# A change to a kernel

A Trainium2 kernel in raw Bass. Each change is traced through the code before it is run; then its result is given, and at the end why.

## The inputs

From the reference program:

~~~python
kernel_name = 'mk_perceiver_d1_seqx_r4_138c11'
~~~

The reference program's inputs, by name, type and shape:

~~~text
x: float32 [32, 64, 256]
ctx_1024: float32 [32, 1601, 256]
L0_xattn_Wq: float32 [256, 256]
L0_xattn_bq: float32 [256]
L0_xattn_Wk: float32 [256, 256]
L0_xattn_bk: float32 [256]
L0_xattn_Wv: float32 [256, 256]
L0_xattn_bv: float32 [256]
L0_xattn_Wp: float32 [256, 256]
L0_xattn_bp: float32 [256]
L0_attn_attn_circuit_params: float32 [16, 16]
L0_attn_ffn_circuit_params: float32 [16]
L0_attn_w1: float32 [1024, 16]
L0_attn_b1: float32 [1024]
L0_attn_w2: float32 [256, 1024]
L0_attn_b2: float32 [256]
L0_attn_gamma1: float32 [256]
L0_attn_beta1: float32 [256]
L0_attn_gamma2: float32 [256]
L0_attn_beta2: float32 [256]
L0_ffn_sg: float32 [704, 256]
L0_ffn_su: float32 [704, 256]
L0_ffn_sd: float32 [256, 704]
L0_ffn_rg: float32 [7, 704, 256]
L0_ffn_ru: float32 [7, 704, 256]
L0_ffn_rd: float32 [7, 256, 704]
L0_ffn_wr: float32 [7, 256]
L0_ffn_rb: float32 [7]
~~~

## The kernel

This version passes the check below. Parts that the changes do not touch are left out, as marked.

~~~python
import numpy as np
from contextlib import ExitStack
import concourse.bass as bass
from concourse import mybir
F32 = mybir.dt.float32
F32R = mybir.dt.float32r
ALU = mybir.AluOpType
ACT = mybir.ActivationFunctionType
AX = mybir.AxisListType
P = 128
B, SQ, D = 32, 64, 256
SK = 1601
H, HD = 16, 16
NC = D // P
PAIRS = H // 2
QK = 4
KQ = 402
SKP = QK * KQ
KLAST = SK - (QK - 1) * KQ
KT = -(-SK // P)
KTL = SK - (KT - 1) * P
TG = -(-KT // 4)
NT = B * SQ // P
# ... lines 24 to 29 stand in the diff
FC = FF // P
E, EI = 7, 704
EC = -(-EI // P)
NEXP = E + 1
TOK = B * SQ
GT = 4
NG = NT // GT
TWO_PI_PARTS = (6.28125, 1.93500518798828125e-3, 3.0199159819567e-7)
ROUND = 12582912.0
def rows_keys(t):
    return P if t < KT - 1 else KTL
def project_queries(nc, x, wq, bq, ident, q_scr):
    with ExitStack() as ctx:
        sb = lambda n, s, d=F32: ctx.enter_context(nc.sbuf_tensor(n, s, d))
        sem = lambda n: ctx.enter_context(nc.semaphore(n))
        x_sb = sb("q_x", [P, NT, D])
        wq_sb = sb("q_wq", [P, NC, D])
        bq_sb = sb("q_bq", [P, NC])
        id_sb = sb("q_id", [P, P])
# ... lines 49 to 53 left out
        xT = sb("q_xT", [P, NC, TOK])
        qT = sb("q_qT", [P, 2, 512])
        q_hi = sb("q_hi", [P, NC, TOK], F32R)
        q_lo = sb("q_lo", [P, NC, TOK], F32R)
        ps_t = ctx.enter_context(nc.psum_tensor("q_pst", [P, 2, 512], F32))
        ps_q = ctx.enter_context(nc.psum_tensor("q_psq", [P, 2, 512], F32))
        w_loaded, x_loaded, stored = sem("q_w_loaded"), sem("q_x_loaded"), sem("q_stored")
        stat_done, aggr_done, var_done, pow_set, pow_done, norm_done = (
            sem("q_stat"), sem("q_aggr"), sem("q_var"), sem("q_pset"), sem("q_pow"), sem("q_norm"))
        t_filled, t_copied, q_filled, q_biased, q_split = (
            sem("q_tf"), sem("q_tc"), sem("q_qf"), sem("q_qb"), sem("q_split"))
        block = ctx.enter_context(nc.Block())
        @block.sync
        def _(sp):
            sp.dma_start(x_sb[:], x.rearrange("t p d -> p t d")).then_inc(x_loaded, 16)
            sp.dma_start(wq_sb[:], wq).then_inc(w_loaded, 16)
# ... lines 70 to 77 stand in the diff
            nc.gpsimd.memset(expo[:], -0.5).then_inc(pow_set, 1)
            pool.wait_ge(pow_set, 1)
            pool.wait_ge(var_done, 1)
            nc.gpsimd.tensor_tensor(out=rstd[:], in0=vare[:], in1=expo[:], op=ALU.pow).then_inc(pow_done, 1)
        @block.vector
        def _(dve):
            dve.wait_ge(x_loaded, 16)
            for t in range(NT):
                nc.vector.bn_stats(out=stats[:, t, :], in_=x_sb[:, t, :]).then_inc(stat_done, 1)
            for t in range(NT):
                dve.wait_ge(stat_done, t + 1)
                nc.vector.bn_aggr(out=mv[:, t, :], in_=stats[:, t, :]).then_inc(aggr_done, 1)
            dve.wait_ge(aggr_done, NT)
            nc.vector.tensor_scalar(vare[:], mv[:, :, 1], EPS, None, ALU.add).then_inc(var_done, 1)
            dve.wait_ge(pow_done, 1)
            for t in range(NT):
                nc.vector.tensor_scalar(x_sb[:, t, :], x_sb[:, t, :], mv[:, t, 0:1], rstd[:, t:t + 1],
                                        ALU.subtract, ALU.mult).then_inc(norm_done, 1)
            for i in range(NC * NG):
# ... lines 97 to 100 left out
                nc.vector.tensor_scalar(qT[:, i % 2, :], ps_q[:, i % 2, :], bq_sb[:, m:m + 1], SCALE,
                                        ALU.add, ALU.mult).then_inc(q_biased, 1)
                dve.wait_ge(q_biased, i + 1)
                hi = q_hi[:, m, g * 512:(g + 1) * 512]
                nc.vector.tensor_copy(hi, qT[:, i % 2, :]).then_inc(q_split, 1)
                dve.wait_ge(q_split, 2 * i + 1)
                nc.vector.tensor_tensor(q_lo[:, m, g * 512:(g + 1) * 512], qT[:, i % 2, :], hi.bitcast(F32),
# ... lines 108 to 115 left out
        def _(pe):
            pe.wait_ge(w_loaded, 48)
            for g in range(NG):
                for k in range(NC):
# ... lines 120 to 123 left out
                    for j in range(GT):
                        mm = nc.tensor.transpose(ps_t[:, i % 2, j * P:(j + 1) * P],
                                                 x_sb[:, GT * g + j, k * P:(k + 1) * P], id_sb[:])
                    mm.then_inc(t_filled, 1)
            for g in range(NG):
                pe.wait_ge(t_copied, NC * (g + 1))
                for m in range(NC):
                    i = g * NC + m
                    if i >= 2:
                        pe.wait_ge(q_biased, i - 1)
                    for k in range(NC):
                        mm = nc.tensor.matmul(ps_q[:, i % 2, :], wq_sb[:, k, m * P:(m + 1) * P],
                                              xT[:, k, g * 512:(g + 1) * 512], start=(k == 0), stop=(k == NC - 1))
                    mm.then_inc(q_filled, 1)
def cross_attention(nc, ctxT, x, q_scr, wk, bk, wv, bv, wp, rows, ident, sel4, hmask, x1_scr):
    with ExitStack() as ctx:
        sb = lambda n, s, d=F32: ctx.enter_context(nc.sbuf_tensor(n, s, d))
        ps = lambda n, s: ctx.enter_context(nc.psum_tensor(n, s, F32))
# ... lines 142 to 148 stand in the diff
        w_raw = probs[:, 0, 0:2 * NC * D].rearrange("p (w k d) -> p w k d", w=2, k=NC)
        w_hi, w_lo = sb("a_whi", [P, 2, NC, D], F32R), sb("a_wlo", [P, 2, NC, D], F32R)
# ... lines 151 to 159 stand in the diff
        nmax = sb("a_nmax", [P, 2, PAIRS])
        esum = sb("a_esum", [P, 2, PAIRS, 2])
        rsum, rinv = sb("a_rsum", [P, PAIRS]), sb("a_rinv", [P, PAIRS])
        o_head = sb("a_oh", [P, PAIRS, HD])
        oT = sb("a_oT", [P, 2, P])
# ... lines 165 to 170 stand in the diff
        t_filled, t_copied_act, t_copied_dve = sem("a_tf"), sem("a_tca"), sem("a_tcd")
        o_filled, o_copied = sem("a_of"), sem("a_oc")
        sum_filled, sum_step, head_ready, hT_filled, hT_copied = (
            sem("a_suf"), sem("a_sus"), sem("a_hr"), sem("a_htf"), sem("a_htc"))
        y_filled, y_biased, x1_ready, x1_free = sem("a_yf"), sem("a_yb"), sem("a_x1r"), sem("a_x1f")
# ... lines 176 to 201 stand in the diff
            with sp.Fori(1, NT - 1) as it:
                body(it, False, False)
            body(NT - 1, False, True)
            sp.wait_ge(x1_ready, NT - 1)
            sp.dma_start(x_t[:], x[NT - 1]).then_inc(x_loaded, 16)
            sp.wait_ge(x1_ready, NT)
            sp.dma_start(x1_scr[NT - 1], x1_t[:]).then_inc(x1_free, 16)
            sp.wait_ge(x1_free, 16 * NT + 1)
        @block.gpsimd
        def _(pool):
            def split_ctx(n, s):
                pool.wait_ge(ctx_loaded, 16 * n + 16)
                nc.gpsimd.tensor_tensor(out=tick[:], in0=tick[:], in1=tick[:], op=ALU.mult).then_inc(ticked, 1)
                nc.gpsimd.tensor_copy(c_hi[:, s], raw[:]).then_inc(ctx_hi_done, 1)
                pool.wait_ge(ctx_hi_done, n + 1)
# ... lines 217 to 232 stand in the diff
            nc.gpsimd.tensor_copy(w_hi[:], w_raw).then_inc(w_split, 1)
            pool.wait_ge(w_split, 1)
            nc.gpsimd.tensor_tensor(out=w_lo[:], in0=w_raw, in1=w_hi[:].bitcast(F32), op=ALU.subtract).then_inc(w_split, 1)
            split_ctx(0, 0)
            spread_queries(0, 0)
            split_ctx(1, 1)
            def body(it, first, last):
                for b in range(2):
                    n = 2 * it + b
                    if not (last and b == 1):
                        if not (first and b == 0):
                            pool.wait_ge(s_filled, PAIRS * n)
                        spread_queries(n + 1, (b + 1) % 2)
                    if not last:
                        pool.wait_ge(kv_filled, STEPS * (n + 1))
# ... lines 248 to 253 left out
        def _(act):
# ... lines 255 to 257 left out
            def exponentials(g, b, p):
                act.wait_ge(max_ready, g + 1)
                pr = probs[:, p % 2, :].rearrange("p (b k) -> p b k", b=QK)
                bias = nmax[:, b, p:p + 1]
                nc.scalar.activation(pr[:, 0:QK - 1, :], ps_s[:, 0:QK - 1, 0:KQ], ACT.Exp, bias=bias,
                                     accum_out=esum[:, b, p, 0:1])
                nc.scalar.activation(pr[:, QK - 1, 0:KLAST], ps_s[:, QK - 1, 0:KLAST], ACT.Exp, bias=bias,
# ... lines 265 to 268 left out
            def body(it, first, last):
                for b in range(2):
                    for p in range(PAIRS):
                        g = PAIRS * (2 * it + b) + p
                        start = first and b == 0 and p == 0
# ... lines 274 to 277 left out
                        if not start:
                            copy_out(g - 1, b if p > 0 else 1 - b, (p - 1) % PAIRS)
            body(0, True, False)
            with act.Fori(1, NT - 1) as it:
                body(it, False, False)
            body(NT - 1, False, True)
            g = PAIRS * B - 1
            copy_tiles(g, 0)
            copy_tiles(g, 1)
            copy_out(g, 1, PAIRS - 1)
        @block.vector
        def _(dve):
            def row_max(g, b, p):
                dve.wait_ge(s_filled, g + 1)
# ... lines 292 to 306 stand in the diff
                        nc.vector.tensor_copy(v_sb[0:KTL, slot, t, :], ps_k[0:KTL, 0:D]).then_inc(kv_copied, 1)
            def copy_tiles(g, i):
                dve.wait_ge(t_filled, TG * g + i + 1)
                if i < TG - 1:
                    nc.vector.tensor_copy(pT[:, 4 * i:4 * i + 4, :], ps_t[:, i % 2, :].rearrange("p (t q) -> p t q", q=P)).then_inc(t_copied_dve, 1)
                else:
                    nc.vector.tensor_copy(pT[0:KTL, KT - 1, :], ps_t[0:KTL, i % 2, 0:P]).then_inc(t_copied_dve, 1)
            def normalise(n, b):
                dve.wait_ge(probs_ready, PAIRS * (n + 1))
                nc.vector.tensor_tensor(rsum[:], esum[:, b, :, 0], esum[:, b, :, 1], ALU.add).then_inc(sum_step, 1)
                dve.wait_ge(sum_step, 2 * n + 1)
                nc.vector.reciprocal(rinv[:], rsum[:]).then_inc(sum_step, 1)
                dve.wait_ge(sum_step, 2 * n + 2)
                dve.wait_ge(sum_filled, n + 1)
                for e in range(2):
                    r = slice(SQ * e, SQ * (e + 1))
                    last = nc.vector.tensor_tensor(
                        o_head[r, :, :], ps_k[r, 0:D].rearrange("p (j e d) -> p j e d", e=2, d=HD)[:, :, e, :],
                        rinv[r, :].unsqueeze(2).to_broadcast([SQ, PAIRS, HD]), ALU.mult)
                last.then_inc(head_ready, 1)
            def copy_heads(n, b):
                dve.wait_ge(hT_filled, n + 1)
                for e in range(2):
                    last = nc.vector.tensor_scalar(oT[:, e, SQ * b:SQ * (b + 1)], ps_k[:, SQ * e:SQ * (e + 1)],
                                                   bv_sb[:, e:e + 1], None, ALU.add)
                last.then_inc(hT_copied, 1)
            def residual(t):
                dve.wait_ge(y_filled, t + 1)
                nc.vector.tensor_tensor(y_t[:], ps_k[:, 0:D], bp_sb[:], ALU.add).then_inc(y_biased, 1)
                dve.wait_ge(y_biased, t + 1)
                dve.wait_ge(x_loaded, 16 * (t + 1))
                dve.wait_ge(x1_free, 16 * t + 1)
                nc.vector.tensor_tensor(x1_t[:], y_t[:], x_t[:], ALU.add).then_inc(x1_ready, 1)
            nc.vector.memset(x1_t[:], 0.0).then_inc(x1_free, 1)
            dve.wait_ge(const_loaded, 16 * 9)
            for s in range(STEPS):
                copy_step(0, 0, s)
            def body(it, first, last):
                for b in range(2):
                    n = 2 * it + b
                    ahead = not (last and b == 1)
                    behind = not (first and b == 0)
# ... lines 349 to 361 stand in the diff
                            copy_heads(n - 1, 1 - b)
                        if behind and p == 5 and b == 0:
                            residual(it - 1)
            body(0, True, False)
            with dve.Fori(1, NT - 1) as it:
                body(it, False, False)
            body(NT - 1, False, True)
            copy_tiles(PAIRS * B - 1, 2)
            copy_tiles(PAIRS * B - 1, 3)
            normalise(B - 1, 1)
            copy_heads(B - 1, 1)
            residual(NT - 1)
        @block.tensor
        def _(pe):
            def three(out, a, b, start, stop):
                nc.tensor.matmul(out, a[0], b[0], start=start, stop=False)
                nc.tensor.matmul(out, a[0], b[1], start=False, stop=False)
                return nc.tensor.matmul(out, a[1], b[0], start=False, stop=stop)
# ... lines 380 to 403 stand in the diff
                    r = rows_keys(t)
                    mm = nc.tensor.transpose(ps_t[0:r, i % 2, (t % 4) * P:(t % 4 + 1) * P],
                                             probs[:, p % 2, t * P:t * P + r], id_sb[:])
                mm.then_inc(t_filled, 1)
            def weigh(b, p, i):
                for t in range(4 * i, min(4 * i + 4, KT)):
                    r, c = rows_keys(t), 32 * (t % 4)
                    mm = nc.tensor.matmul(ps_o[c:c + 32, 0:P], v_sb[0:r, b, t, 32 * p:32 * p + 32], pT[0:r, t, :],
                                          start=(t < 4), stop=(t + 4 >= KT))
                return mm
            def sum_parts(n, b):
                pe.wait_ge(o_copied, PAIRS * (n + 1))
                for p in range(PAIRS):
                    mm = nc.tensor.matmul(ps_k[:, 32 * p:32 * p + 32], o_part[:, b, p, :], sel_sb[:], start=True, stop=True)
                mm.then_inc(sum_filled, 1)
            def turn_heads(n):
                pe.wait_ge(head_ready, n + 1)
                nc.tensor.transpose(ps_k[:, 0:P], o_head[:].rearrange("p j d -> p (j d)"), id_sb[:]).then_inc(hT_filled, 1)
            def project_out(t):
                pe.wait_ge(hT_copied, 2 * t + 2)
                for e in range(2):
                    mm = nc.tensor.matmul(ps_k[:, 0:D], oT[:, e, :], wp_sb[:, e, :], start=(e == 0), stop=(e == 1))
                mm.then_inc(y_filled, 1)
            def slot_tail(g, p, b, n, slot, steps):
                if g is not None:
                    if not isinstance(g, int) or g > 0:
                        pe.wait_ge(t_copied_dve, 2 * g)
                    turn(p, 0)
                    turn(p, 1)
                if steps:
                    step(n, slot, steps[0])
                if g is not None:
                    pe.wait_ge(t_copied_act, 2 * g + 1)
                    if not isinstance(g, int) or g > 0:
                        pe.wait_ge(o_copied, g)
                    weigh(b, p, 0)
                    turn(p, 2)
                    pe.wait_ge(t_copied_act, 2 * g + 2)
                    weigh(b, p, 1)
                    turn(p, 3)
                if len(steps) > 1:
                    step(n, slot, steps[1])
                if g is not None:
                    pe.wait_ge(t_copied_dve, 2 * g + 2)
                    weigh(b, p, 2)
                    weigh(b, p, 3).then_inc(o_filled, 1)
            pe.wait_ge(const_loaded, 16 * 9)
            pe.wait_ge(w_split, 2)
            pe.wait_ge(ctx_split, 1)
            for s in range(STEPS):
                step(0, 0, s)
            def body(it, first, last):
                for b in range(2):
                    n = 2 * it + b
                    ahead = not (last and b == 1)
                    behind = not (first and b == 0)
                    pe.wait_ge(bd_ready, n + 1)
                    pe.wait_ge(kv_copied, STEPS * (n + 1))
                    if ahead:
# ... lines 463 to 473 stand in the diff
                            pe.wait_ge(hT_copied, n)
                        if behind and p == 6 and b == 0:
                            pe.wait_ge(y_biased, it)
# ... lines 477 to 483 stand in the diff
                            turn_heads(n - 1)
                        if behind and p == 5 and b == 0:
                            project_out(it - 1)
            body(0, True, False)
            with pe.Fori(1, NT - 1) as it:
                body(it, False, False)
            body(NT - 1, False, True)
            pe.wait_ge(probs_ready, PAIRS * B)
            slot_tail(PAIRS * B - 1, PAIRS - 1, 1, None, 0, [])
            sum_parts(B - 1, 1)
            turn_heads(B - 1)
            project_out(NT - 1)
class Chain:
    def __init__(self, eng, sem):
        self.eng, self.sem, self.n = eng, sem, 0
    def __call__(self, ins):
        self.n += 1
        ins.then_inc(self.sem, 1)
        return self.n
    def wait(self, n=None):
        self.eng.wait_ge(self.sem, self.n if n is None else n)
def circuit_ffn(nc, x1_scr, rows, w1, b1, w2, wr, rb, ident, x2_scr, x3_scr, mix_scr):
    with ExitStack() as ctx:
        sb = lambda n, s, d=F32: ctx.enter_context(nc.sbuf_tensor(n, s, d))
        ps = lambda n, s: ctx.enter_context(nc.psum_tensor(n, s, F32))
        sem = lambda n: ctx.enter_context(nc.semaphore(n))
        x1, a, t, c = (sb(f"f_{n}", [P, NT, D]) for n in ("x1", "a", "t", "c"))
        row = sb("f_rows", [P, 6, D])
# ... lines 512 to 515 left out
        w1_sb, b1_sb, w2_sb = sb("f_w1", [16, FF]), sb("f_b1", [P, FC]), sb("f_w2", [P, FC, D])
        wr_sb, rb_sb, id_sb = sb("f_wr", [P, NC, E]), sb("f_rb", [P, E]), sb("f_id", [P, P])
# ... lines 518 to 522 left out
        loaded, stored = sem("f_ld"), sem("f_st")
        dv, var_done, pow_done, angle_ready, sin_done, x3_ready = sem("f_dv"), sem("f_vd"), sem("f_pd"), sem("f_ar"), sem("f_sd"), sem("f_x3r")
        qt_filled, qt_copied, h_filled, h_copied, f_filled, f_added = sem("f_qf"), sem("f_qc"), sem("f_hf"), sem("f_hc"), sem("f_ff"), sem("f_fa")
        xt_filled, xt_copied, l_filled, exp_in, exp_done, mix_ready = sem("f_xf"), sem("f_xc"), sem("f_lf"), sem("f_ei"), sem("f_ed"), sem("f_mr")
        q_ready, x2_ready = sem("f_qr"), sem("f_x2r")
# ... lines 528 to 530 left out
        def _(sp):
            for dst, src in ((x1[:], x1_scr.rearrange("t p d -> p t d")), (row[:], rows), (w1_sb[:], w1), (b1_sb[:], b1),
                             (w2_sb[:], w2), (wr_sb[:], wr), (rb_sb[:], rb), (id_sb[:], ident)):
                sp.dma_start(dst, src).then_inc(loaded, 16)
            sp.wait_ge(x2_ready, 1)
            sp.dma_start(x2_scr.rearrange("t p d -> p t d"), x1[:]).then_inc(stored, 16)
            sp.wait_ge(x3_ready, 1)
            sp.dma_start(x3_scr.rearrange("t p d -> p t d"), a[:]).then_inc(stored, 16)
            sp.wait_ge(mix_ready, 1)
            sp.dma_start(mix_scr, mix[:]).then_inc(stored, 16)
            sp.wait_ge(stored, 48)
# ... lines 542 to 549 left out
        def _(dve):
# ... lines 551 to 555 left out
            def bc(r, n=NT):
                return row[:, r, :].unsqueeze(1).to_broadcast([P, n, D])
            def layer_norm(dst, src):
                for i in range(NT):
                    ch(nc.vector.bn_stats(out=stats[:, i, :], in_=src[:, i, :]))
# ... lines 561 to 567 left out
                for i in range(NT):
                    ch(nc.vector.tensor_scalar(dst[:, i, :], src[:, i, :], mv[:, i, 0:1], rstd[:, i:i + 1], ALU.subtract, ALU.mult))
                ch.wait()
            def angle(dst, src, tmp):
                v(nc.vector.tensor_scalar(tmp, src, 1.0 / (2.0 * np.pi), ROUND, ALU.mult, ALU.add))
                v(nc.vector.tensor_scalar(tmp, tmp, ROUND, None, ALU.subtract))
                v(nc.vector.scalar_tensor_tensor(out=dst, in0=tmp, scalar=-TWO_PI_PARTS[0], in1=src, op0=ALU.mult, op1=ALU.add))
                v(nc.vector.scalar_tensor_tensor(out=dst, in0=tmp, scalar=-TWO_PI_PARTS[1], in1=dst, op0=ALU.mult, op1=ALU.add))
                v(nc.vector.scalar_tensor_tensor(out=dst, in0=tmp, scalar=-TWO_PI_PARTS[2], in1=dst, op0=ALU.mult, op1=ALU.add))
                nc.vector.scalar_tensor_tensor(out=dst, in0=dst, scalar=-1.0, in1=dst, op0=ALU.mult, op1=ALU.max).then_inc(angle_ready, 1)
            def cumprod(z):
                for j in range(1, 16):
                    v(nc.vector.tensor_tensor(z[:, :, j], z[:, :, j], z[:, :, j - 1], ALU.mult))
            v(nc.vector.memset(half_pi[:], float(np.pi / 2)))
# ... lines 582 to 589 left out
            v(nc.vector.tensor_tensor(a[:], a[:], bc(G1), ALU.mult))
# ... lines 591 to 599 left out
            for g in range(NG):
                dve.wait_ge(qt_filled, g + 1)
                nc.vector.tensor_copy(qT[:], ps_q[:]).then_inc(qt_copied, 1)
                for j in range(GT):
                    i = g * GT + j
                    dve.wait_ge(f_filled, i + 1)
                    nc.vector.tensor_tensor(c[:, i, :], ps_f[:, i % 2, 0:D], t[:, i, :], ALU.add).then_inc(f_added, 1)
            dve.wait_ge(f_added, NT)
            layer_norm(a, c)
            v(nc.vector.tensor_tensor(a[:], a[:], bc(G2), ALU.mult))
# ... lines 610 to 621 left out
            bt = lambda z, n=E: z.unsqueeze(2).to_broadcast([P, NT, n])
            v(nc.vector.tensor_tensor(lg[:], ps_l[:, 0:NT * E].rearrange("p (t e) -> p t e", e=E), rb_sb[:].unsqueeze(1).to_broadcast([P, NT, E]), ALU.add))
# ... lines 624 to 628 left out
            v(nc.vector.tensor_tensor(pr[:], pr[:], bt(tiny[:]), ALU.mult))
# ... lines 630 to 637 left out
            v(nc.vector.tensor_tensor(pr[:], pr[:], rank[:], ALU.mult))
# ... lines 639 to 641 left out
            v(nc.vector.tensor_tensor(mix[:, :, 1:], pr[:], bt(tiny[:]), ALU.mult))
# ... lines 643 to 660 left out
        def _(pe):
            pe.wait_ge(loaded, 16 * 8)
            pe.wait_ge(q_ready, 1)
            for g in range(NG):
                if g > 0:
                    pe.wait_ge(qt_copied, g)
                for j in range(GT):
                    mm = nc.tensor.transpose(ps_q[:, j * P:(j + 1) * P], qt[:, g * GT + j, :], id_sb[:])
                mm.then_inc(qt_filled, 1)
# ... lines 670 to 676 left out
                for j in range(GT):
# ... lines 678 to 680 left out
                    for m in range(FC):
                        mm = nc.tensor.matmul(ps_f[:, i % 2, 0:D], hT[:, m, j * P:(j + 1) * P], w2_sb[:, m, :], start=(m == 0), stop=(m == FC - 1))
                    mm.then_inc(f_filled, 1)
            pe.wait_ge(x3_ready, 1)
            for i in range(NT):
                if i >= 2:
                    pe.wait_ge(xt_copied, i - 1)
                for k in range(NC):
                    mm = nc.tensor.transpose(ps_x[:, i % 2, k * P:(k + 1) * P], a[:, i, k * P:(k + 1) * P], id_sb[:])
                mm.then_inc(xt_filled, 1)
                pe.wait_ge(xt_copied, i + 1)
                for k in range(NC):
                    mm = nc.tensor.matmul(ps_l[:, i * E:(i + 1) * E], xT[:, i % 2, k, :], wr_sb[:, k, :], start=(k == 0), stop=(k == NC - 1))
                mm.then_inc(l_filled, 1)
def experts(nc, x2_scr, x3_scr, mix_scr, wg, wu, wd, ident, out):
    with ExitStack() as ctx:
        sb = lambda n, s, d=F32: ctx.enter_context(nc.sbuf_tensor(n, s, d))
        ps = lambda n, s: ctx.enter_context(nc.psum_tensor(n, s, F32))
        sem = lambda n: ctx.enter_context(nc.semaphore(n))
        IP = EC * P
        tick = sb("e_tick", [P, 1])
        ticked = sem("e_tk")
        acc, xr, mix, id_sb = sb("e_acc", [P, NT, D]), sb("e_x", [P, D]), sb("e_mix", [P, NT, NEXP]), sb("e_id", [P, P])
        x_hi, x_lo = sb("e_xhi", [P, NC, TOK], F32R), sb("e_xlo", [P, NC, TOK], F32R)
        g_raw, u_raw, d_raw = sb("e_gr", [P, NC, IP]), sb("e_ur", [P, NC, IP]), sb("e_dr", [P, EC, D])
        g_hi, g_lo, u_hi, u_lo = (sb(f"e_{n}", [P, NC, IP], F32R) for n in ("gh", "gl", "uh", "ul"))
        d_hi, d_lo = (sb(f"e_{n}", [P, EC, D], F32R) for n in ("dh", "dl"))
# ... lines 708 to 710 left out
        loaded, x_loaded, w_loaded, stored = sem("e_ld"), sem("e_xl"), sem("e_wl"), sem("e_st")
        xt_filled, x_split, w_hi_done, w_split = sem("e_xf"), sem("e_xs"), sem("e_wh"), sem("e_ws")
        g_filled, g_done, h_done, h_hi_done, h_split = sem("e_gf"), sem("e_gd"), sem("e_hd"), sem("e_hhd"), sem("e_hs")
        y_filled, y_added = sem("e_yf"), sem("e_ya")
# ... lines 715 to 718 left out
        def _(sp):
            sp.dma_start(id_sb[:], ident).then_inc(loaded, 16)
# ... lines 721 to 726 left out
            def load(e):
                for dst, src in ((g_raw, wg), (u_raw, wu), (d_raw, wd)):
                    sp.dma_start(dst[:], src[bass.ds(e, 1)].rearrange("a p k i -> p (a k) i")).then_inc(w_loaded, 16)
# ... lines 730 to 734 left out
            sp.dma_start(out.rearrange("t p d -> p t d"), acc[:]).then_inc(stored, 16)
            sp.wait_ge(stored, 16)
        @block.gpsimd
        def _(pool):
            def split(e):
                pool.wait_ge(w_loaded, 16 * WG * (e + 1))
                if not isinstance(e, int) or e > 0:
                    pool.wait_ge(y_filled, NT * e)
                nc.gpsimd.tensor_tensor(out=tick[:], in0=tick[:], in1=tick[:], op=ALU.mult).then_inc(ticked, 1)
                for raw_w, hi in ((g_raw, g_hi), (u_raw, u_hi), (d_raw, d_hi)):
                    nc.gpsimd.tensor_copy(hi[:], raw_w[:]).then_inc(w_hi_done, 1)
                for i, (raw_w, hi, lo) in enumerate(((g_raw, g_hi, g_lo), (u_raw, u_hi, u_lo), (d_raw, d_hi, d_lo))):
                    pool.wait_ge(w_hi_done, WG * e + i + 1)
                    nc.gpsimd.tensor_tensor(out=lo[:], in0=raw_w[:], in1=hi[:].bitcast(F32), op=ALU.subtract).then_inc(w_split, 1)
# ... lines 749 to 754 left out
        def _(dve):
            dve.wait_ge(loaded, 48)
            for t in range(NT):
                dve.wait_ge(xt_filled, t + 1)
                src = ps_x[:, t % 2, 0:NC * P].rearrange("p (k t) -> p k t", k=NC)
                hi = x_hi[:, :, t * P:(t + 1) * P]
                nc.vector.tensor_copy(hi, src).then_inc(x_split, 1)
                dve.wait_ge(x_split, 2 * t + 1)
                nc.vector.tensor_tensor(x_lo[:, :, t * P:(t + 1) * P], src, hi.bitcast(F32), ALU.subtract).then_inc(x_split, 1)
            def body(e, first):
                for g in range(NG):
                    for c in range(EC):
                        i = PER * e + EC * g + c
                        dve.wait_ge(g_done, i + 1)
                        if c == 0 and not (first and g == 0):
                            dve.wait_ge(y_filled, NT * e + GT * g)
                        nc.vector.tensor_tensor(h[:, c % 2, :], ps_u[:, c % 2, :], act_g[:, c % 2, :], ALU.mult).then_inc(h_done, 1)
# ... lines 772 to 775 left out
                    for j in range(GT):
                        t = GT * g + j
                        dve.wait_ge(y_filled, NT * e + t + 1)
                        nc.vector.scalar_tensor_tensor(out=acc[:, t, :], in0=ps_y[:, t % 2, 0:D], scalar=mix_e(e, t),
                                                       in1=acc[:, t, :], op0=ALU.mult, op1=ALU.add).then_inc(y_added, 1)
            def mix_e(e, t):
                return mix[:, t, bass.ds(e, 1)]
# ... lines 783 to 786 left out
        def _(act):
            def body(e):
                for g in range(NG):
                    for c in range(EC):
                        i = PER * e + EC * g + c
                        act.wait_ge(g_filled, i + 1)
                        if not (isinstance(i, int) and i < 2):
# ... lines 794 to 799 left out
        def _(pe):
            def three(out, a, b, start, stop):
                nc.tensor.matmul(out, a[0], b[0], start=start, stop=False)
                nc.tensor.matmul(out, a[0], b[1], start=False, stop=False)
                return nc.tensor.matmul(out, a[1], b[0], start=False, stop=stop)
            pe.wait_ge(loaded, 48)
            for t in range(NT):
# ... lines 807 to 809 left out
                for k in range(NC):
                    mm = nc.tensor.transpose(ps_x[:, t % 2, k * P:(k + 1) * P], xr[:, k * P:(k + 1) * P], id_sb[:])
                mm.then_inc(xt_filled, 1)
            pe.wait_ge(x_split, 2 * NT)
            def body(e, first):
                pe.wait_ge(w_split, WG * (e + 1))
                for g in range(NG):
                    cols = slice(g * 512, (g + 1) * 512)
                    for c in range(EC):
                        i = PER * e + EC * g + c
                        if not (isinstance(i, int) and i < 2):
                            pe.wait_ge(h_done, i - 1)
                        for bank, w in ((ps_g, (g_hi, g_lo)), (ps_u, (u_hi, u_lo))):
                            for k in range(NC):
                                mm = three(bank[:, c % 2, :], [z[:, k, c * P:(c + 1) * P] for z in w],
                                           [z[:, k, cols] for z in (x_hi, x_lo)], k == 0, k == NC - 1)
                        mm.then_inc(g_filled, 1)
                    pe.wait_ge(h_split, PER * e + EC * (g + 1))
                    for j in range(GT):
                        t = GT * g + j
                        if not (first and t < 2):
                            pe.wait_ge(y_added, NT * e + t - 1)
                        for c in range(EC):
                            mm = three(ps_y[:, t % 2, 0:D], [z[:, c, j * P:(j + 1) * P] for z in (h_hi, h_lo)],
                                       [z[:, c, :] for z in (d_hi, d_lo)], c == 0, c == EC - 1)
                        mm.then_inc(y_filled, 1)
            body(0, True)
            with pe.Fori(1, NEXP) as e:
                body(e, False)
# ... lines 839 to 845 stand in the diff
    cross_attention(nc, ins["ctxT"], ins["x"], q_scr, ins["wk"], ins["bk"], ins["wv"], ins["bv"], ins["wp"],
                    ins["rows"], ins["ident"], ins["sel4"], ins["hmask"], x1_scr)
    circuit_ffn(nc, x1_scr, ins["rows"], ins["w1"], ins["b1"], ins["w2"], ins["wr"], ins["rb"], ins["ident"],
                x2_scr, x3_scr, mix_scr)
    experts(nc, x2_scr, x3_scr, mix_scr, ins["wg"], ins["wu"], ins["wd"], ins["ident"], out)
def kernel(**inputs):
    import concourse.bacc as bacc
    from concourse.bass_utils import run_bass_kernel_spmd as run
    a = {k: np.asarray(v) for k, v in inputs.items()}
    chunked = lambda m: np.ascontiguousarray(m.reshape(m.shape[0] // P, P, -1).transpose(1, 0, 2))
    wide = lambda r: np.broadcast_to(r, (P,) + r.shape)
    ctx = a["ctx_1024"]
    ctx = np.concatenate([ctx, np.repeat(ctx[:, -1:], SKP - SK, axis=1)], axis=1)
    heads = lambda v: v.reshape(PAIRS, 2, HD, *v.shape[1:]).swapaxes(0, 1).reshape(2, P, *v.shape[1:])
    pad = EC * P - EI
    def up(shared, routed):
        w = np.concatenate([shared[None], routed]).transpose(0, 2, 1)
        w = np.pad(w, ((0, 0), (0, 0), (0, pad)))
        return w.reshape(NEXP, NC, P, EC * P).transpose(0, 2, 1, 3)
    wd = np.concatenate([a["L0_ffn_sd"][None], a["L0_ffn_rd"]]).transpose(0, 2, 1)
    wd = np.pad(wd, ((0, 0), (0, pad), (0, 0))).reshape(NEXP, EC, P, D).transpose(0, 2, 1, 3)
    data = {
        "x": a["x"].reshape(NT, P, D),
        "ctxT": ctx.transpose(0, 2, 1).reshape(B, NC, P, SKP).transpose(0, 2, 1, 3),
        "wq": chunked(a["L0_xattn_Wq"].T), "bq": a["L0_xattn_bq"].reshape(NC, P).T,
        "wk": chunked(a["L0_xattn_Wk"].T), "bk": a["L0_xattn_bk"].reshape(NC, P).T,
        "wv": chunked(a["L0_xattn_Wv"].T), "bv": heads(a["L0_xattn_bv"]).T,
        "wp": heads(np.ascontiguousarray(a["L0_xattn_Wp"].T)).transpose(1, 0, 2),
        "rows": wide(np.stack([a["L0_xattn_bp"], a["L0_attn_gamma1"], a["L0_attn_beta1"], a["L0_attn_b2"],
                               a["L0_attn_gamma2"], a["L0_attn_beta2"]])),
        "w1": a["L0_attn_w1"].T, "b1": a["L0_attn_b1"].reshape(FC, P).T, "w2": chunked(a["L0_attn_w2"].T),
        "wr": chunked(a["L0_ffn_wr"].T), "rb": wide(a["L0_ffn_rb"]),
# ... lines 878 to 884 stand in the diff
    for name in data:
        data[name] = np.ascontiguousarray(data[name])
        ins[name] = nc.dram_tensor("in_" + name, data[name].shape, mybir.dt.from_np(data[name].dtype), kind="ExternalInput").ap()
    out = nc.dram_tensor("out", (NT, P, D), F32, kind="ExternalOutput").ap()
    build(nc, ins, out)
    r = run(nc, [{"in_" + k: v for k, v in data.items()}], core_ids=[0])
    return r.results[0]["out"].reshape(B, SQ, D)
~~~

## The check

Each version is built for the chip and then run in the instruction-level simulator with its race detector on. The run must end, and the outputs must be finite and agree with the reference within bounds. A version can fail by a data race, a semaphore race, a deadlock, NaN or inf, wrong values, a read of memory that it has not written, or a refusal by the build. The simulator fills memory that was never written with NaN and refuses most reads of bytes that still belong to an earlier tile.

## Change 1, to the kernel above

~~~diff
--- before.py
+++ after.py
@@ -24,6 +24,13 @@
 KSTEPS = NC * QK
 VSTEPS = -(-KT // 2)
 STEPS = KSTEPS + VSTEPS
+V_ORDER = [("v", 2 * i) for i in range(VSTEPS)]
+K_ORDER = [("k", i // QK, i % QK) for i in range(KSTEPS)]
+STEP_ORDER = V_ORDER[0:4] + K_ORDER[0:QK] + V_ORDER[4:] + K_ORDER[QK:]
+PAIR_STEPS = [[0, 1], [2, 3], [4, 5], [6, 7], [8, 9], [10], [11, 12], [13, 14]]
+HALF = PAIRS // NC
+STACK = 3 * 32
+COPIES = 16 * 3 * HALF
 SCALE = float(HD) ** 0.5
 EPS = 1e-5
 FF = 1024
@@ -70,8 +77,8 @@
             sp.dma_start(bq_sb[:], bq).then_inc(w_loaded, 16)
             sp.dma_start(id_sb[:], ident).then_inc(w_loaded, 16)
             sp.wait_ge(q_split, 2 * NC * NG)
-            sp.dma_start(q_scr[:, 0], q_hi[:].bitcast(F32)).then_inc(stored, 16)
-            sp.dma_start(q_scr[:, 1], q_lo[:].bitcast(F32)).then_inc(stored, 16)
+            sp.dma_start(q_scr[0].rearrange("(m p) t -> p m t", p=P), q_hi[:].bitcast(F32)).then_inc(stored, 16)
+            sp.dma_start(q_scr[1].rearrange("(m p) t -> p m t", p=P), q_lo[:].bitcast(F32)).then_inc(stored, 16)
             sp.wait_ge(stored, 32)
         @block.gpsimd
         def _(pool):
@@ -142,7 +149,8 @@
         sem = lambda n: ctx.enter_context(nc.semaphore(n))
         raw = sb("a_raw", [P, NC, SKP])
         c_hi, c_lo = sb("a_chi", [P, 2, NC, SKP], F32R), sb("a_clo", [P, 2, NC, SKP], F32R)
-        k_hi, k_lo = sb("a_khi", [P, 2, NC, SKP], F32R), sb("a_klo", [P, 2, NC, SKP], F32R)
+        k_hi, k_lo = sb("a_khi", [P, SKP], F32R), sb("a_klo", [P, SKP], F32R)
+        k_st = sb("a_kst", [STACK, PAIRS, SKP], F32R)
         v_sb = sb("a_v", [P, 2, KT, D])
         probs = sb("a_probs", [P, 2, SKP])
         pT = sb("a_pT", [P, KT, P])
@@ -151,9 +159,9 @@
         bk_sb, bv_sb = sb("a_bk", [P, NC]), sb("a_bv", [P, 2])
         wp_sb = sb("a_wp", [P, 2, D])
         bp_sb = sb("a_bp", [P, D])
-        id_sb, sel_sb, hm_sb = sb("a_id", [P, P]), sb("a_sel", [P, 32]), sb("a_hm", [P, 8])
-        q_sb = sb("a_q", [P, 2, NC, SQ])
-        bd_hi, bd_lo = sb("a_bdhi", [P, 2, NC, 8 * SQ], F32R), sb("a_bdlo", [P, 2, NC, 8 * SQ], F32R)
+        id_sb, sel_sb, hm_sb = sb("a_id", [P, P]), sb("a_sel", [P, 32]), sb("a_hm", [STACK, 2])
+        q_sb = sb("a_q", [STACK, PAIRS, SQ])
+        bd = sb("a_bd", [STACK, 2, PAIRS, P], F32R)
         o_part = sb("a_op", [P, 2, PAIRS, P])
         tick = sb("a_tick", [P, 1])
         ticked = sem("a_tk")
@@ -165,6 +173,7 @@
         x_t, y_t, x1_t = sb("a_x", [P, D]), sb("a_y", [P, D]), sb("a_x1", [P, D])
         ps_s, ps_t, ps_o, ps_k = ps("a_pss", [P, QK, 512]), ps("a_pst", [P, 2, 512]), ps("a_pso", [P, 512]), ps("a_psk", [P, 512])
         const_loaded, ctx_loaded, q_loaded, x_loaded = sem("a_cl"), sem("a_ctxl"), sem("a_ql"), sem("a_xl")
+        stacked = [sem("a_st0"), sem("a_st1")]
         w_split, ctx_hi_done, ctx_split, bd_ready = sem("a_ws"), sem("a_ch"), sem("a_cs"), sem("a_bd")
         kv_filled, k_hi_done, kv_copied = sem("a_kvf"), sem("a_khd"), sem("a_kvc")
         s_filled, max_ready, probs_ready = sem("a_sf"), sem("a_mr"), sem("a_pr")
@@ -176,26 +185,46 @@
         block = ctx.enter_context(nc.Block())
         @block.sync
         def _(sp):
+            def load_queries(n):
+                for i, part in enumerate((0, 0, 1)):
+                    src = q_scr[part, :, bass.ds(n * SQ, SQ)].rearrange("(p r) t -> r p t", r=32)
+                    sp.dma_start(q_sb[32 * i:32 * i + 32], src).then_inc(q_loaded, 16)
+            def stack_keys(m):
+                for j in range(HALF):
+                    for i, part in enumerate((k_hi, k_lo, k_hi)):
+                        sp.dma_start(k_st[32 * i:32 * i + 32, HALF * m + j, :].bitcast(F32),
+                                     part[32 * j:32 * j + 32, :].bitcast(F32)).then_inc(stacked[m], 16)
             sp.dma_start(w_raw[:, 0], wk).then_inc(const_loaded, 16)
             sp.dma_start(w_raw[:, 1], wv).then_inc(const_loaded, 16)
             sp.dma_start(raw[:], ctxT[0]).then_inc(ctx_loaded, 16)
-            sp.dma_start(q_sb[:], q_scr[:, :, :, 0:SQ]).then_inc(q_loaded, 16)
+            load_queries(0)
             for dst, src in ((bk_sb[:], bk), (bv_sb[:], bv), (wp_sb[:], wp), (bp_sb[:], rows[:, 0]),
                              (id_sb[:], ident), (sel_sb[:], sel4), (hm_sb[:], hmask)):
                 sp.dma_start(dst, src).then_inc(const_loaded, 16)
             sp.wait_ge(ctx_split, 1)
             sp.dma_start(raw[:], ctxT[1]).then_inc(ctx_loaded, 16)
+            sp.wait_ge(kv_copied, STEP_ORDER.index(("k", 0, QK - 1)) + 1)
+            stack_keys(0)
             def body(it, first, last):
                 for b in range(2):
                     n = 2 * it + b
+                    sp.wait_ge(kv_copied, STEPS * (n + 1))
+                    if not (first and b == 0):
+                        sp.wait_ge(s_filled, PAIRS * n)
+                    stack_keys(1)
                     if not (last and b == 1):
                         sp.wait_ge(bd_ready, n + 1)
-                        sp.dma_start(q_sb[:], q_scr[:, :, :, bass.ds((n + 1) * SQ, SQ)]).then_inc(q_loaded, 16)
+                        load_queries(n + 1)
                     if not last:
                         sp.wait_ge(ctx_split, n + 2)
                         sp.dma_start(raw[:], ctxT[bass.ds(n + 2, 1)].rearrange("a p k s -> p (a k) s")).then_inc(ctx_loaded, 16)
                     if b == 0 and not first:
                         sp.dma_start(x_t[:], x[bass.ds(it - 1, 1)].rearrange("a p d -> (a p) d")).then_inc(x_loaded, 16)
+                    if not (last and b == 1):
+                        sp.wait_ge(kv_copied, STEPS * (n + 1) + STEP_ORDER.index(("k", 0, QK - 1)) + 1)
+                        sp.wait_ge(s_filled, PAIRS * n + HALF)
+                        stack_keys(0)
+                    if b == 0 and not first:
                         sp.wait_ge(x1_ready, it)
                         sp.dma_start(x1_scr[bass.ds(it - 1, 1)].rearrange("a p d -> (a p) d"), x1_t[:]).then_inc(x1_free, 16)
             body(0, True, False)
@@ -217,16 +246,12 @@
                 nc.gpsimd.tensor_tensor(out=c_lo[:, s], in0=raw[:], in1=c_hi[:, s].bitcast(F32),
                                         op=ALU.subtract).then_inc(ctx_split, 1)
             def spread_queries(n, s):
-                pool.wait_ge(q_loaded, 16 * n + 16)
-                for part, dst in ((0, bd_hi), (1, bd_lo)):
-                    for m in range(NC):
-                        last = nc.gpsimd.tensor_tensor(
-                            out=dst[:, s, m, :].rearrange("p (h q) -> p h q", h=8),
-                            in0=q_sb[:, part, m, :].unsqueeze(1).to_broadcast([P, 8, SQ]),
-                            in1=hm_sb[:].unsqueeze(2).to_broadcast([P, 8, SQ]), op=ALU.mult)
-                        if part == 0 or m == 0:
-                            continue
-                        last.then_inc(bd_ready, 1)
+                pool.wait_ge(q_loaded, 48 * n + 48)
+                nc.gpsimd.tensor_tensor(
+                    out=bd[:, s].rearrange("r p (h q) -> r p h q", h=2),
+                    in0=q_sb[:].unsqueeze(2).to_broadcast([STACK, PAIRS, 2, SQ]),
+                    in1=hm_sb[:].unsqueeze(1).unsqueeze(3).to_broadcast([STACK, PAIRS, 2, SQ]),
+                    op=ALU.mult).then_inc(bd_ready, 1)
             nc.gpsimd.memset(tick[:], 0.0).then_inc(ticked, 1)
             pool.wait_ge(ticked, 1)
             pool.wait_ge(const_loaded, 16 * 9)
@@ -292,15 +317,20 @@
                 nc.vector.tensor_reduce(nmax[:, b, p:p + 1], ps_s[:, :, 0:KQ], AX.XY, ALU.max, negate=True).then_inc(max_ready, 1)
             def copy_step(n, slot, s):
                 dve.wait_ge(kv_filled, STEPS * n + s + 1)
-                if s < KSTEPS:
-                    m, q = s // QK, s % QK
-                    hi, lo = (t[:, slot, m, q * KQ:(q + 1) * KQ] for t in (k_hi, k_lo))
+                kind, *at = STEP_ORDER[s]
+                if kind == "k":
+                    m, q = at
+                    if q == 0 and m == 1:
+                        dve.wait_ge(stacked[0], COPIES * (n + 1))
+                    if q == 0 and m == 0 and not (isinstance(n, int) and n == 0):
+                        dve.wait_ge(stacked[1], COPIES * n)
+                    hi, lo = (t[:, q * KQ:(q + 1) * KQ] for t in (k_hi, k_lo))
                     nc.vector.tensor_scalar(hi, ps_k[:, 0:KQ], bk_sb[:, m:m + 1], None, ALU.add).then_inc(k_hi_done, 1)
-                    dve.wait_ge(k_hi_done, KSTEPS * n + s + 1)
+                    dve.wait_ge(k_hi_done, KSTEPS * n + QK * m + q + 1)
                     nc.vector.scalar_tensor_tensor(out=lo, in0=ps_k[:, 0:KQ], scalar=bk_sb[:, m:m + 1], in1=hi.bitcast(F32),
                                                    op0=ALU.add, op1=ALU.subtract).then_inc(kv_copied, 1)
                 else:
-                    t = 2 * (s - KSTEPS)
+                    t = at[0]
                     if t < KT - 1:
                         nc.vector.tensor_copy(v_sb[:, slot, t:t + 2, :], ps_k[:].rearrange("p (t d) -> p t d", t=2)).then_inc(kv_copied, 1)
                     else:
@@ -349,13 +379,14 @@
                     for p in range(PAIRS):
                         g = PAIRS * n + p
                         row_max(g, b, p)
-                        if ahead:
-                            copy_step(n + 1, 1 - b, 2 * p)
+                        steps = PAIR_STEPS[p] if ahead else []
+                        if steps:
+                            copy_step(n + 1, 1 - b, steps[0])
                         if behind or p > 0:
                             copy_tiles(g - 1, 2)
                             copy_tiles(g - 1, 3)
-                        if ahead and 2 * p + 1 < STEPS:
-                            copy_step(n + 1, 1 - b, 2 * p + 1)
+                        if len(steps) > 1:
+                            copy_step(n + 1, 1 - b, steps[1])
                         if behind and p == 1:
                             normalise(n - 1, 1 - b)
                         if behind and p == 3:
@@ -380,24 +411,23 @@
             def step(n, slot, s, after=None):
                 if not isinstance(n, int) or STEPS * n + s > 0:
                     pe.wait_ge(kv_copied, STEPS * n + s)
-                if s < KSTEPS:
-                    m, q = s // QK, s % QK
+                kind, *at = STEP_ORDER[s]
+                if kind == "k":
+                    m, q = at
                     for k in range(NC):
                         mm = three(ps_k[:, 0:KQ], [w[:, 0, k, m * P:(m + 1) * P] for w in (w_hi, w_lo)],
                                    [c[:, slot, k, q * KQ:(q + 1) * KQ] for c in (c_hi, c_lo)], k == 0, k == NC - 1)
                 else:
-                    for t in range(2 * (s - KSTEPS), min(2 * (s - KSTEPS) + 2, KT)):
+                    for t in range(at[0], min(at[0] + 2, KT)):
                         r = rows_keys(t)
                         for k in range(NC):
                             mm = three(ps_k[0:r, (t % 2) * D:(t % 2 + 1) * D],
                                        [c[:, slot, k, t * P:t * P + r] for c in (c_hi, c_lo)],
                                        [w[:, 1, k, :] for w in (w_hi, w_lo)], k == 0, k == NC - 1)
                 mm.then_inc(kv_filled, 1)
-            def scores(g, b, p):
-                m, j = p // 4, p % 4
+            def scores(b, p):
                 for q in range(QK):
-                    mm = three(ps_s[:, q, 0:KQ], [w[:, b, m, j * P:(j + 1) * P] for w in (bd_hi, bd_lo)],
-                               [k[:, b, m, q * KQ:(q + 1) * KQ] for k in (k_hi, k_lo)], True, True)
+                    mm = nc.tensor.matmul(ps_s[:, q, 0:KQ], bd[:, b, p, :], k_st[:, p, q * KQ:(q + 1) * KQ], start=True, stop=True)
                 mm.then_inc(s_filled, 1)
             def turn(p, i):
                 for t in range(4 * i, min(4 * i + 4, KT)):
@@ -463,11 +493,13 @@
                         pe.wait_ge(ctx_split, n + 2)
                     for p in range(PAIRS):
                         g = PAIRS * n + p
+                        if p % HALF == 0:
+                            pe.wait_ge(stacked[p // HALF], COPIES * (n + 1))
                         if behind or p > 0:
                             pe.wait_ge(probs_ready, g)
-                        scores(g, b, p)
+                        scores(b, p)
                         before = g - 1 if behind or p > 0 else None
-                        steps = [s for s in (2 * p, 2 * p + 1) if ahead and s < STEPS]
+                        steps = PAIR_STEPS[p] if ahead else []
                         if behind and p == 2:
                             pe.wait_ge(head_ready, n)
                         if behind and p == 4:
@@ -477,7 +509,7 @@
                         slot_tail(before, (p - 1) % PAIRS, b if p > 0 else 1 - b, n + 1, 1 - b, steps)
                         if behind and p in (1, 3) or (behind and p == 5 and b == 0):
                             if ahead:
-                                pe.wait_ge(kv_copied, STEPS * (n + 1) + 2 * p + 2)
+                                pe.wait_ge(kv_copied, STEPS * (n + 1) + steps[-1] + 1)
                         if behind and p == 1:
                             sum_parts(n - 1, 1 - b)
                         if behind and p == 3:
@@ -839,7 +871,7 @@
 def build(nc, ins, out):
     def scratch(name, shape):
         return nc.dram_tensor(name, shape, F32, kind="Internal").ap()
-    q_scr = scratch("q_scr", [P, 2, NC, TOK])
+    q_scr = scratch("q_scr", [2, D, TOK])
     x1_scr, x2_scr, x3_scr = (scratch(n, [NT, P, D]) for n in ("x1_scr", "x2_scr", "x3_scr"))
     mix_scr = scratch("mix_scr", [P, NT, NEXP])
     project_queries(nc, ins["x"], ins["wq"], ins["bq"], ins["ident"], q_scr)
@@ -878,7 +910,7 @@
         "wg": up(a["L0_ffn_sg"], a["L0_ffn_rg"]), "wu": up(a["L0_ffn_su"], a["L0_ffn_ru"]), "wd": wd,
         "ident": np.eye(P, dtype=np.float32),
         "sel4": np.tile(np.eye(32, dtype=np.float32), (4, 1)),
-        "hmask": np.repeat(np.eye(8, dtype=np.float32), HD, axis=0),
+        "hmask": np.tile(np.repeat(np.eye(2, dtype=np.float32), HD, axis=0), (3, 1)),
     }
     nc = bacc.Bacc("TRN2", target_bir_lowering=False, num_devices=1)
     ins = {}
~~~

### Trace

1. Hunks in order.
- Constants: STEP_ORDER, PAIR_STEPS, HALF, STACK, COPIES.
- project_queries: stores to the new q_scr layout.
- SBUF: k_hi/k_lo lose slot and m; new k_st, q_sb, bd, hm_sb shapes; semaphores stacked[0..1].
- SP: load_queries, stack_keys, new waits.
- Pool: spread_queries is one op.
- DVE copy_step and body: new step order.
- PE step, scores, body: new order, K=96 scores, stacked waits.
- build: q_scr [2, D, TOK]. Host: hmask [96, 2].

2. Constants. KT=13, KTL=65, KSTEPS=8, VSTEPS=7, STEPS=15. STEP_ORDER indices: 0-3 are V tiles 0,2,4,6; 4-7 are K m=0; 8-10 are V tiles 8,10,12; 11-14 are K m=1. PAIR_STEPS names 0..14 once each. COPIES = 16*3*4 = 192. `STEP_ORDER.index(("k", 0, QK - 1)) + 1` is 8.

3. Does SBUF still fit? Bytes per partition: raw 12864; c_hi/c_lo 51456; k_hi/k_lo 12864; k_st 51456; v_sb 26624; probs 12864; pT 6656; w_hi/w_lo 8192; bk/bv 16; wp 2048; bp 1024; id/sel/hm 648; q_sb 2048; bd 8192; o_part 8192; tick 4; nmax/esum/rsum/rinv 256; o_head 512; oT 1024; x_t/y_t/x1_t 3072. The sum is 210012. The Trainium skill's SBUF page gives about 208 KiB usable, which is 212992. About 2980 bytes remain, so it fits.

4. Layout and arithmetic. Feature 32p+r of q_scr lands in q_sb[32i+r, p], with parts hi, hi, lo. stack_keys puts hi, lo, hi of `part[32 * j:32 * j + 32, :]` at k_st index 4m+j, which is p. The contraction gives q_hi·k_hi + q_hi·k_lo + q_lo·k_hi, the same three products as before. hmask row r picks head r//16 and the output rows are (h q). K=96 from partition 0 with M=128 and N=402 stays in one bank. All 96 rows of q_sb and k_st are written before the first read. The DMA bitcasts both ends to F32, so it performs no cast on the SP queue. The values are correct.

5. Is single-buffered k_hi/k_lo overwritten before it is copied? K m=1 waits `stacked[0], COPIES * (n + 1)`; K m=0 of batch n waits `stacked[1], COPIES * n`. For batch 1 that is 192, meaning the m=1 copies of batch 0 have landed. For batch 31 it is 5952. Both directions close.

6. Is k_st overwritten under scores? stack_keys(0) for n+1 waits s_filled 8n+4, after pairs 0-3 of batch n; stack_keys(1) for n waits s_filled 8n. PE waits on stacked at p=0 and p=4. Each next batch on a stacked semaphore is issued only after PE and DVE have passed the previous full count, so late and early DMA increments cannot be mixed. q_loaded moves by 48 and the next load waits bd_ready; it closes too.

7. Can SP deadlock? Preamble: kv_copied reaches 8 before DVE's step 11 asks for stacked[0] ≥ 192, so SP can supply it. Middle batch n: stack_keys(1) needs kv_copied 15(n+1) and s_filled 8n, both done when the pairs of n start. stack_keys(0) needs kv_copied 15(n+1)+8 and s_filled 8n+4, met around p=3, and precedes the x1_ready wait met at p=5. DVE needs it only at p=6. Last batch: the m=1 copies are issued after kv_copied 480, and no m=0 copies follow. No cycle appears.

8. ps_k reuse: `steps[-1] + 1` gives 4, 8 and 11 at p=1, 3 and 5, which are the steps issued so far. The following head_ready, hT_copied and y_biased waits remain. This closes.

9. The reorder also moves V copies from pairs 4-7 to pair 0. Who still reads v_sb in the slot being filled? Take batch n=1 (it=0, b=1), p=0. DVE runs `row_max(g, b, p)`, which waits s_filled 9, then `copy_step(n + 1, 1 - b, steps[0])` = copy_step(2, 0, 0). Its wait is kv_filled ≥ 31; the kind is "v" and t=0, so it writes v_sb[:, 0, 0:2, :].

10. PE at the same place calls `slot_tail(before, (p - 1) % PAIRS, b if p > 0 else 1 - b, n + 1, 1 - b, steps)` with before=7, pair 7, b argument 0 and slot 0. Order inside: turn(7, 0), turn(7, 1), `step(n, slot, steps[0])`, which raises kv_filled to 31, then waits t_copied_act ≥ 15 and o_copied ≥ 7, then `weigh(b, p, 0)`. That weigh reads v_sb[0:r, 0, t, 224:256] for t=0..3. These are batch 0's values for its last pair.

11. Does any wait order the DVE write after that read? The kv_filled increment is on step 0, before the weigh in PE program order. s_filled 9 comes from scores, earlier still. DVE's copy_tiles(g - 1, 2) comes after the copy. So nothing makes DVE wait for the weigh.

12. Does any wait order the read after the write? PE's waits between step 0 and weigh are t_copied_act and o_copied, raised for pair 7's tiles and pair 6's output; neither carries DVE's V copy. The next kv_copied wait is in steps[1], after weigh(…, 0) and weigh(…, 1). So v_sb slot 0, tiles 0-1, is read by PE and written by DVE with no order. Even the reverse order would mix batch 2's V into batch 0's last pair.

13. Extent: step 1 (tiles 2-3) is issued by PE after weigh 0 and 1, and DVE waits for it, so those tiles are ordered by in-order matmuls. Later V tiles at p=1, 4 and 5 come after pair 7's tail. At n=0 p=0 there is no tail. The fault therefore repeats at p=0 for every n from 1 to 30. Under the old order, step 0 was a K step and V tiles began at p=4, well past the tail.

14. Weighing: the new stacking, semaphores, space and mask close. The v_sb overlap first met at batch 1, pair 0 lacks an ordering edge on every schedule. The race detector should report it before any value comparison; wrong values are the secondary consequence. The forecast is a data race on v_sb.

Verdict before the run: it fails with a data race (chance of passing: 4 in 100).

### Result

The version failed with a data race.

~~~text
RaceCondition: Single-core race (core 0)
WRITE(a_v) without proper synchronization with prior op READ(a_v) which is PE instruction #539, but this WRITE is only synchronized with PE instructions through #538.
Prior Instruction I-2765 :  PE Matmult wait:S[a_oc]>=7 out=[dt.float32@a_pso_set:[[512, 32], [1, 128]]] in=[dt.float32@a_pT_set:[[1664, 128], [1, 128]], dt.float32@a_v_set+224:[[6656, 128], [1, 32]]] start_tensor_calc=True stop_tensor_calc=False tile_size=(128, 32) tile_position=(0, 0) 
Current Instruction I-1409 : DVE TensorCopy wait:S[a_kvf]>=31 out=[dt.float32@a_v_set:[[6656, 128], [1, 512]]] in=[dt.float32@a_psk_set:[[512, 128], [1, 512]]]  update:S[a_kvc]++1
~~~

## Trying a fix

Trace steps 9 to 11 found this: the DVE write to `a_v` after `a_kvf`>=31 covers the batch 0 values that PE #539, after `a_oc`>=7, reads. The repair must issue `steps[0]` after `weigh(b, p, 0)`, so `kv_filled` carries that read; `STEP_ORDER` and the stacking waits stay.

~~~diff
--- before.py
+++ after.py
@@ -461,11 +461,11 @@
                     turn(p, 0)
                     turn(p, 1)
-                if steps:
-                    step(n, slot, steps[0])
-                if g is not None:
                     pe.wait_ge(t_copied_act, 2 * g + 1)
                     if not isinstance(g, int) or g > 0:
                         pe.wait_ge(o_copied, g)
                     weigh(b, p, 0)
+                if steps:
+                    step(n, slot, steps[0])
+                if g is not None:
                     turn(p, 2)
                     pe.wait_ge(t_copied_act, 2 * g + 2)
~~~

DVE's copy of tiles 0 and 1 waits for a `kv_filled` increment that now follows all four matmuls of `weigh(b, p, 0)`. Tiles 2 and 3 were already ordered. The new risk is a cycle: PE waits for ACT before the step, but ACT likely needs only `row_max` and the first turns, both ahead of DVE's `copy_step`. No count or space changes. A second fault behind the first remains possible, though the stacking waits close on recount. Chance of passing: 88 in 100.

The patched version passed the check.

The patched version passed, not run on a chip, so the race is gone and the likely-marked guess that ACT's left-out lines close no cycle held. The patch cures it, but moves `steps[0]` at all pairs where only pair 0 needs it, and gives up that step as PE work ahead of the `t_copied_act` wait. "The repair must issue `steps[0]` after `weigh(b, p, 0)`" is too strong: leaving pair 0's first place empty, with its steps moved to later places, should also serve.

## Why change 1 failed

The deciding rule is the message's: a write needs synchronization with the prior read. The Trainium skill's overview calls unsynced concurrent access to the same memory a real hazard. Before the change step 0 was a K step, and V steps began at pair 4, after the previous batch's last weighs. If DVE's write lands before that weigh, batch 2's V enters batch 0's last pair; this was not run on a chip.

The trace in hindsight. The forecast before the first run was right, and steps 9 to 11 decided it. Step 9's "to pair 0" is loose, since `PAIR_STEPS` puts the V copies at pairs 0, 1, 4 and 5, as step 13 has it.

The increments of t_copied_act and o_copied stand in left-out lines, so step 12 partly infers who raises them. The space sum recounts to 210012 bytes. The patched version leaves the stacking, the `q_scr` layout and the mask as they were and passed, which supports steps 3 to 8.

The wait before `stack_keys(0)` in `body` would not need its s_filled part: with kv_copied at 15(n+1)+8, DVE has already passed `row_max` of pair 3, which needs s_filled 8n+4.

To carry over. When pipeline steps are reordered so that a different buffer is refilled at a given slot, check that some wait ahead of the refill counts an increment ordered after the last read of the buffer's old contents, including the reads in the previous batch's tail.
